# A change to a kernel

A Trainium2 kernel in raw Bass for eight cores. Each change is traced through the code before it is run; then its result is given, and at the end why.

## The inputs

From the reference program:

~~~python
kernel_name = 'mk_seq_postln_d1_jaxref_1024_22cbdc'
def setup_inputs(seed: int = 0):
    np.random.seed(seed)
    _w = jnp.asarray
    def _L0_attn_setup():
        import jax, jax.numpy as jnp
        import numpy as np
        DIM = 1024
        NUM_HEADS = 16
        NUM_GROUPS = 8
        def grouped_linear(x, w, b):
            B, N, Cin = x.shape
            G = w.shape[0]
            xg = x.reshape(B, N, G, Cin // G)
            out = jnp.einsum('bngi,gio->bngo', xg, w)
            out = out.reshape(B, N, -1)
            if b is not None:
                out = out + b
            return out
        key = jax.random.key(seed)
        k1, k2, k3, k4 = jax.random.split(key, 4)
        G = NUM_GROUPS
        x = jax.random.normal(k1, (2, 2048, DIM), dtype=jnp.float32)
        w_qkv = jax.random.normal(k2, (G, DIM // G, 3 * DIM // G), dtype=jnp.float32) * (DIM // G) ** (-0.5)
        w_proj = jax.random.normal(k3, (G, DIM // G, DIM // G), dtype=jnp.float32) * (DIM // G) ** (-0.5)
        b_proj = jax.random.normal(k4, (DIM,), dtype=jnp.float32) * 0.02
        return {'x': x, 'w_qkv': w_qkv, 'w_proj': w_proj, 'b_proj': b_proj}
    _L0_attn_in = _L0_attn_setup()
    def _L0_ffn_setup():
        import jax, jax.numpy as jnp
        import numpy as np
        HIDDEN = 1024
        INNER = 4096
        def _weight_quant(w):
            scale = 1.0 / jnp.clip(jnp.mean(jnp.abs(w)), 1e-05)
            wq = jnp.clip(jnp.round(w * scale), -1.0, 1.0) / scale
            return w + jax.lax.stop_gradient(wq - w)
        def _act_quant(x):
            scale = 127.0 / jnp.clip(jnp.max(jnp.abs(x), axis=-1, keepdims=True), 1e-05)
            xq = jnp.clip(jnp.round(x * scale), -128.0, 127.0) / scale
            return x + jax.lax.stop_gradient(xq - x)
        def _bitlinear(x, w):
            return jnp.einsum('bsi,oi->bso', _act_quant(x), _weight_quant(w))
        key = jax.random.key(seed)
        k0, k1, k2, k3 = jax.random.split(key, 4)
        x = jax.random.normal(k0, (4, 2048, HIDDEN), dtype=jnp.float32)
        w_gate = jax.random.normal(k1, (INNER, HIDDEN), dtype=jnp.float32) / np.sqrt(HIDDEN)
        w_up = jax.random.normal(k2, (INNER, HIDDEN), dtype=jnp.float32) / np.sqrt(HIDDEN)
        w_down = jax.random.normal(k3, (HIDDEN, INNER), dtype=jnp.float32) / np.sqrt(INNER)
        return {'x': x, 'w_gate': w_gate, 'w_up': w_up, 'w_down': w_down}
    _L0_ffn_in = _L0_ffn_setup()
    _d = {
        "L0_attn_x": _L0_attn_in["x"],
        "L0_attn_w_qkv": _L0_attn_in["w_qkv"],
        "L0_attn_w_proj": _L0_attn_in["w_proj"],
        "L0_attn_b_proj": _L0_attn_in["b_proj"],
        "L0_ffn_w_gate": _L0_ffn_in["w_gate"],
        "L0_ffn_w_up": _L0_ffn_in["w_up"],
        "L0_ffn_w_down": _L0_ffn_in["w_down"],
    }
    _x0 = _d["L0_attn_x"]
    _d["L0_attn_x"] = jax.random.normal(jax.random.fold_in(jax.random.key(seed), 1), (8, 2048, 1024), dtype=_x0.dtype)
    del _x0
    return _d
~~~

## The kernel

This version passes the check below. Parts that the changes do not touch are left out, as marked.

~~~python
import contextlib
from collections import deque
import numpy as np
import concourse.bass as bass
import concourse.mybir as mybir
from concourse.bass_utils import run_bass_kernel_spmd
F32 = mybir.dt.float32
BF16 = mybir.dt.bfloat16
FP16 = mybir.dt.float16
FP8 = mybir.dt.float8e4
I32 = mybir.dt.int32
I8 = mybir.dt.int8
# ... lines 13 to 17 left out
RND = 1536.0
BASE = 16512
LIMIT = 229344
NSTEP = 512
FIRST_SUM = 14
HALF = NSTEP // 2
PIECES = ((2, 0), (0, 0), (5, 0), (2, 1), (5, 1), (2, 2), (5, 2), (2, 3), (5, 3), (0, 1), (0, 2), (0, 3))
# ... lines 25 to 30 stand in the diff
    return P, qc, kc
class Schedule:
    def __init__(self):
        self.units = []
        self.place = {}
        self.counts = {}
        self.bank_user = {}
        self.slot_user = {}
        self.unit = 0
        self.now = 0
        self.step = 0
        self.later = []
# ... lines 43 to 45 left out
        self.bg = deque()
        self.bg_credit = 0.0
        self.pend = deque()
        self.d_done = 0
        self.pair_i = 0
        self.pairs = [(6, 7)]
        self.loaded = 0
        self.done_loads = set()
        self.slot_load = {}
        self.hold = True
# ... lines 56 to 61 stand in the diff
        self.slots_at_t0 = None
        self.slots_at_d0 = None
        self.make()
    def put(self, *unit):
        self.units.append(unit)
    def count(self, what, key, by=1):
        n = self.counts.get(what, 0)
        self.place[(what, key)] = n
        self.counts[what] = n + by
    def n(self, what, key):
        return self.place[(what, key)] + 1
    def take_bank(self, b, key):
        before = self.bank_user.get(b)
        self.bank_user[b] = key
        return 0 if before is None else self.n("evac", before)
    def weight_order(self):
        order = []
        xgroups = {0: 3, 8: 6, 16: 1, 26: 4, 36: 7}
        sums = [("sum", 1, k) for k in range(32)] + [("sum", 0, k) for k in range(22, 32)]
        ns = 0
        for n, (_, w, k) in enumerate(sums):
# ... lines 83 to 177 left out
        w, k, b, what = self.second.popleft()
# ... lines 179 to 183 left out
    def total(self, w, b):
        key = ("wtot", w)
        free = self.take_bank(b, key)
# ... lines 187 to 199 left out
        while (w, k) not in self.tern:
# ... lines 201 to 207 left out
    def run_later(self, force=False):
        again = True
        while again:
            again = False
            for n, (when, what, x) in enumerate(self.later):
                if force or when <= self.now:
                    self.later.pop(n)
                    if what == "mult":
                        self.count("mult", x)
                        self.put("mult", x)
                    elif self.gu_on:
                        self.totals.append(x)
                    else:
                        self.unit += 1
                        self.total(x, 6 + (self.unit - 1) % 2)
                    again = True
                    break
    def qkv(self, p, what, j):
        key = (p, what, j)
        b = 6 + self.unit % 2
        self.unit += 1
        free = self.take_bank(b, key)
# ... lines 230 to 241 left out
    def att_steps(self):
        i = self.step
        if i >= NSTEP:
            return
        for k in range(2):
            if i + 2 + k < NSTEP:
                self.put("st", i + 2 + k)
        if i >= HALF:
            self.count("pv", i)
            self.place[("pv", i + 1)] = self.place[("pv", i)]
            self.put("pv2", i)
            if i % 16 == 14:
                self.norm(i // 16)
        for k in range(2):
            self.now += 1
            if i < HALF:
                self.count("pv", i + k)
                self.put("pv1", i + k)
                if (i + k) % 16 == 15:
                    self.norm(i // 16)
            self.step += 1
            self.run_later()
            P, qc, kc = step_of(i + k)
            if qc == 0 and kc == 4 and 8 <= P + 1 < 16:
                self.put("pair", P + 1)
# ... lines 267 to 274 left out
    def bgstep(self, us):
        left = us + self.bg_credit
        while self.bg and left > 0:
            cost, *unit = self.bg.popleft()
            left -= cost
            kind, t = unit[0], unit[1]
            if kind == "ln0" or kind == "ln1":
                self.count("lnA", (kind, t), 1 if kind == "ln0" else LN_STATS + 1)
            elif kind == "x0":
                self.count("lnA", (kind, t))
            elif kind == "x1":
                self.count("lnA", (kind, t), 6)
            elif kind == "x2":
                self.count("lnA", (kind, t), 2)
            elif kind == "yn0" or kind == "yn1":
                self.count("lnB", (kind, t), 1 if kind == "yn0" else LN_STATS + 1)
            elif kind == "yn2":
                self.count("lnB", (kind, t))
            elif kind == "hmax":
# ... lines 294 to 303 stand in the diff
    def turn(self):
        while self.pend and self.pend[0][0] < self.d_done + 2:
            t, c = self.pend.popleft()
            self.put("hT", t, c)
            self.hT.add((t, c))
    def proj(self, t, hf):
        key = ("proj", t, hf)
        free = self.take_bank(6 + hf, key)
        self.count("proj", (t, hf))
# ... lines 313 to 316 left out
    def gu(self, t, oc, tick):
# ... lines 318 to 321 left out
        for w, b in ((0, gb), (1, ub)):
            key = ("gu", t, oc, w)
            free = self.take_bank(b, key)
            self.put("gu0", t, oc, w, b, free)
            tick(0.62)
            self.count("gu", (t, oc, w))
            self.count("evac", key)
            self.put("gu1", t, oc, w, b)
            if w == 1:
                self.bg.append((0.7, "hmax", t, oc))
# ... lines 332 to 339 stand in the diff
        self.put("sd", t)
        self.count("sd", t)
        for hf in range(2):
            key = ("down", t, hf)
            free = self.take_bank(pr[hf], key)
            for g in range(8):
                if g == 7:
                    self.count("down", (t, hf))
                    self.count("evac", key)
                self.put("down", t, hf, g, pr[hf], free)
                tick(1.1)
# ... lines 351 to 356 stand in the diff
        self.last_limit = [None] * 4
        self.last_abs = 32
        self.wgen = self.weight_units()
        for n, (g, j) in enumerate(PIECES):
            if n < 2:
                self.count("xcast_v", (g, j))
# ... lines 363 to 378 left out
        for i in range(0, 268, 2):
            P = i // 32
# ... lines 381 to 411 left out
        assert not todo
        while self.bg:
            self.bgstep(1.0)
# ... lines 415 to 428 stand in the diff
            acc[0] += rate
# ... lines 430 to 435 stand in the diff
            if not self.wdone:
                self.credit = min(self.credit + 0.8, 2.0)
                if self.credit > 0:
# ... lines 439 to 455 stand in the diff
                if t + 1 < 16:
                    self.put("xb", t + 1)
                    if t + 2 < 16 and (t + 2) // 8 == t // 8:
                        self.put("at", t + 2)
            elif kind == "GU":
                for oc in range(8):
                    self.need_weights(1, 8 * (oc // 2) + 7)
# ... lines 463 to 468 stand in the diff
                        self.need_weights(2, k)
                    self.slots_at_d0 = dict(self.slot_user)
                self.put("xp", t)
            else:
                while (t, 3) not in self.hT:
                    self.bgstep(1.0)
                self.down(t, tick)
        while self.bg:
# ... lines 477 to 480 left out
    def lacks(self, sem, n):
        if n <= self.value.get(sem.name, 0):
            return False
        self.value[sem.name] = n
        return True
class Signals:
    def __init__(self, ctx, nc):
        def one(name):
            return ctx.enter_context(nc.semaphore(name))
        def some(name, n):
# ... lines 491 to 503 stand in the diff
        self.kl, self.vl, self.ql = some("kl", 2), some("vl", 2), some("ql", 2)
        self.at = some("at", 2)
        self.xb, self.atl, self.xps, self.xqT = some("xb", 2), some("atl", 2), some("xps", 2), some("xqT", 2)
        self.hqT = [some(f"hqT{b}_", 4) for b in range(2)]
        self.y2l, self.yst = some("y2l", 2), some("yst", 2)
def build():
    nc = bass.Bass("TRN2", target_bir_lowering=False)
    ctx = contextlib.ExitStack()
    xT_d = nc.dram_tensor("xT", [8, 128, 2048], F32, kind="ExternalInput")
# ... lines 513 to 516 left out
    w_d = [nc.dram_tensor(n, [32, 128, 1024], F32, kind="ExternalInput")
# ... lines 518 to 524 left out
    off = [BASE]
    def alloc(name, shape, dtype, at=None):
        nbytes = mybir.dt.size(dtype)
        for d in shape[1:]:
            nbytes *= d
        nbytes = (nbytes + 31) // 32 * 32
        if at is None:
            at = off[0]
            off[0] = at + nbytes
        assert at + nbytes <= LIMIT, f"SBUF overflow: {name} {at + nbytes}"
        return nc.alloc_sbuf_tensor_at(name, list(shape), dtype, offset=at), at
    W_sb, W_o = [], []
    for n in ("wgq", "wuq", "wdq"):
        t_, wo = alloc(n, [128, 32, 1024], FP8)
# ... lines 539 to 547 stand in the diff
    AT = [alloc(f"AT{i}", [128, 7, 128], BF16)[0] for i in range(2)]
    blo, _ = alloc("blo", [128, 1024], BF16, at=off[0] - 3584)
    b3, _ = alloc("b3", [128, 1024], BF16)
    onesb, _ = alloc("onesb", [128, 128], BF16)
    wproj_sb, _ = alloc("wproj_sb", [128, 1024], BF16)
    XB = [alloc(f"XB{i}", [128, 1024], F32)[0] for i in range(2)]
    XQ, XQo = alloc("XQ", [128, 1024], BF16)
    XQh, _ = alloc("XQh", [128, 1024], FP16, at=XQo)
    G1 = [alloc(f"G1{i}", [128, 1024], I8)[0] for i in range(4)]
    xqT = []
    for i in range(2):
        t_, o_ = alloc(f"xqT{i}", [128, 8, 128], BF16)
        xqT.append(t_)
        if i == 0:
            QS, _ = alloc("QS", [128, 2, 1024], BF16, at=o_)
# ... lines 563 to 568 left out
    bmid, _ = alloc("bmid", [128, 1024], BF16, at=XQo)
    h_sb, hh_sb, h_o = [], [], []
# ... lines 571 to 575 left out
    wqkv_sb, _ = alloc("wqkv_sb", [128, 3072], BF16, at=h_o[0])
    hqT, hqT_o = [], []
    for i in range(2):
        t_, o_ = alloc(f"hqT{i}", [128, 32, 128], BF16)
        hqT.append(t_)
        hqT_o.append(o_)
    Y2, Y2_o = [], []
    for i in range(2):
# ... lines 584 to 589 stand in the diff
    RC = alloc("RC", [128, 16], F32)[0]
    RS = alloc("RS", [128, 16], F32)[0]
    ones, _ = alloc("ones", [128, 128], F32)
    asum, _ = alloc("asum", [128, 96], F32)
    wst, _ = alloc("wst", [128, 24], F32)
    lnA, _ = alloc("lnA", [128, 32], F32)
    lnB, _ = alloc("lnB", [128, 32], F32)
    tsc, _ = alloc("tsc", [128, 16], F32)
    csc, _ = alloc("csc", [128, 16], F32)
    sdc, _ = alloc("sdc", [128, 16], F32)
    hm, _ = alloc("hm", [128, 32], F32)
# ... lines 601 to 607 left out
    ps = ctx.enter_context(nc.psum_tensor("ps", [128, 4096], F32))
    def bank(i, n=1):
        return ps[:, 512 * i: 512 * (i + n)]
    S = Signals(ctx, nc)
# ... lines 612 to 617 left out
    def of_tile(t):
        return 16 * (t // 2 + 1)
    def stored(p):
        return 16 * (p // 2 + 1)
    def rows_stored(P):
        return 16 * (P + 1 - P // 8)
# ... lines 624 to 627 left out
    with nc.Block() as block:
        @block.sync
        def _(e):
# ... lines 631 to 635 left out
            def slot_free(user):
                if user is None:
                    return
                what, key = user
# ... lines 640 to 654 left out
                if what == "wmul_a" and w.lacks(S.wmul_a, v):
                    e.wait_ge(S.wmul_a, v)
                if what == "qkv" and w.lacks(S.qkv, v):
                    e.wait_ge(S.qkv, v)
            for kind, *a in units:
                if kind == "wload":
# ... lines 661 to 663 left out
                    src = xT_d[wi][:, 1024 * k:1024 * k + 1024] if o[0] == "x" else w_d[wi][k]
                    e.dma_start(stage[s][:, :], src).then_inc(S.stg[s], 16)
                elif kind == "xb":
                    t, = a
                    if t >= 2:
                        e.wait_ge(S.lnA, n("lnA", ("x2", t - 2)))
                        e.wait_ge(S.xps[t % 2], of_tile(t - 2))
# ... lines 671 to 681 left out
                        e.wait_ge(S.qst[0], stored(6))
                        e.wait_ge(S.qst[1], stored(7))
                    e.dma_start_transpose(xqT[t % 2][:, :, :], XQ[:, :]).then_inc(S.xqT[t % 2], 16)
# ... lines 685 to 692 stand in the diff
                        for s in ((6, 7), (2, 3))[b]:
                            slot_free(plan.slots_at_t0[s])
                    e.dma_start_transpose(hqT[b][:, 8 * c:8 * c + 8, :],
                                          h_sb[b][:, 1024 * c:1024 * c + 1024]).then_inc(S.hqT[b][c], 16)
                elif kind == "xp":
                    t, = a
                    b = t % 2
                    e.wait_ge(S.xps[b], of_tile(t))
                    if t < 2:
                        slot_free(plan.slots_at_d0[t])
                    else:
                        e.wait_ge(S.yst[b], of_tile(t - 2))
                    e.dma_start(Y2[b][:, :], xp_s[128 * t:128 * t + 128, :]).then_inc(S.y2l[b], 16)
                elif kind == "yn2":
                    t, = a
                    e.wait_ge(S.lnB, n("lnB", ("yn2", t)))
                    e.dma_start(y_d[128 * t:128 * t + 128, :], Y2[t % 2][:, :]).then_inc(S.yst[t % 2], 16)
            for b in range(2):
                e.wait_ge(S.yst[b], of_tile(14))
        @block.scalar
        def _(e):
# ... lines 714 to 716 left out
            for i, co in enumerate((1024, 0, 2048)):
                e.copy(wqkv_sb[:, co:co + 256], stage[6][:, 256 * i:256 * i + 256])._wait_ge(
                    S.w0[i], 16).then_inc(S.wcopy, 1)
            blocks = 0
            for kind, *a in units:
                if kind == "st":
                    i, = a
                    e.activation(P_sb[i % 4][:, :], bank(2 * (i % 2), 2), AF.Exp, bias=-C0,
                                 scale=0.125)._wait_ge(S.st, i + 1).then_inc(S.exp, 1)
                elif kind == "wsum" and a[0][1] == 2:
                    o, = a
                    _, _, k, s, _ = o
                    if w.lacks(S.tern, n("tern", (1, 31))):
                        e.wait_ge(S.tern, n("tern", (1, 31)))
# ... lines 731 to 735 left out
                elif kind == "wmul" and a[0][1] == 2:
                    o, b, _, limited, _ = a
                    _, wi, k, s, loaded = o
                    if limited is not None and w.lacks(S.tern, n("tern", limited)):
                        e.wait_ge(S.tern, n("tern", limited))
                    if w.lacks(S.wstat, 5):
                        e.wait_ge(S.wstat, 5)
                    i = e.activation(G1[b][:, :], stage[s][:, :], AF.Identity, bias=0.0, scale=wst[:, 18:19])
# ... lines 744 to 749 stand in the diff
                    blocks += 1
                    if w.lacks(S.lnA, n("lnA", ("x1", t)) + 3):
                        e.wait_ge(S.lnA, n("lnA", ("x1", t)) + 3)
                    if blocks > 2:
                        before = divmod(8 * t + oc - 2, 8)
                        e.wait_ge(S.evac, n("evac", ("gu", *before, 1)))
                    e.activation(T_sb[j][:, :], bank(b), AF.Tanh, bias=0.0, scale=tsc[:, t:t + 1])._wait_ge(
                        S.gu, n("gu", (t, oc, 0))).then_inc(S.tanh, 1)
        @block.vector
        def _(e):
# ... lines 760 to 764 left out
            def rsqrt(ln, var, out, s, v):
                x, y, a = ln[:, var:var + 1], ln[:, out:out + 1], ln[:, out + 1:out + 2]
                xi, yi, ai = x.bitcast(I32), y.bitcast(I32), a.bitcast(I32)
                e.tensor_scalar(x, x, EPS, None, ALU.add)._wait_ge(s, v).then_inc(s, 1)
                e.tensor_scalar(ai, xi, 1, None, ALU.arith_shift_right)._wait_ge(s, v + 1).then_inc(s, 1)
                e.tensor_scalar(yi, ai, -1, 0x5F3759DF, ALU.mult, ALU.add)._wait_ge(s, v + 2).then_inc(s, 1)
                for r in range(3):
                    u = v + 3 + 3 * r
                    e.tensor_scalar(a, y, y, x, ALU.mult, ALU.mult)._wait_ge(s, u).then_inc(s, 1)
                    e.tensor_scalar(a, a, -0.5, 1.5, ALU.mult, ALU.add)._wait_ge(s, u + 1).then_inc(s, 1)
                    e.tensor_scalar(y, y, a, None, ALU.mult)._wait_ge(s, u + 2).then_inc(s, 1)
            blocks = 0
            for kind, *a in units:
                if kind == "qkv":
                    p, what, j, b, _ = a
                    buf = p % 2
                    if what == "v":
                        if p >= 2:
                            if w.lacks(S.pv, n("pv", 32 * (p - 2) + 31)):
                                e.wait_ge(S.pv, n("pv", 32 * (p - 2) + 31))
# ... lines 785 to 802 left out
                    e.tensor_copy(dst, bank(b))._wait_ge(S.qkv, n("qkv", (p, what, j))).then_inc(S.evac, 1)
                elif kind == "bias":
                    e.memset(b3[:, :], 0.0).then_inc(S.bias, 1)
                    e.wait_ge(S.bias0, 16)
                    e.tensor_copy(b3[0:1, :], bf[0:1, :])._wait_ge(S.bias, 1).then_inc(S.bias, 1)
                    e.tensor_tensor(bf[0:1, :], bf[0:1, :], b3[0:1, :], ALU.subtract)._wait_ge(
                        S.bias, 2).then_inc(S.bias, 1)
                    e.tensor_copy(bmid[0:1, :], bf[0:1, :])._wait_ge(S.bias, 3).then_inc(S.bias, 1)
# ... lines 811 to 905 left out
                elif kind == "proj":
                    t, hf, _ = a
                    b = t % 2
                    sl = slice(512 * hf, 512 * hf + 512)
# ... lines 910 to 946 left out
                elif kind == "x2":
                    t, = a
                    v = n("lnA", ("x2", t))
                    if t >= 1:
                        e.wait_ge(S.xqT[(t - 1) % 2], of_tile(t - 1))
                    e.tensor_scalar(XQh[:, :], XB[t % 2][:, :], lnA[:, 19:20], RND, ALU.mult, ALU.add)._wait_ge(
                        S.lnA, n("lnA", ("x1", t)) + 5).then_inc(S.lnA, 1)
                    e.tensor_scalar(XQ[:, :], XQh[:, :], -RND, None, ALU.add)._wait_ge(S.lnA, v).then_inc(S.lnA, 1)
                elif kind == "gu1":
                    t, oc, wi, b = a
                    T = T_sb[blocks % 2]
                    if wi == 0:
                        e.scalar_tensor_tensor(T[:, :], T[:, :], 1.0, bank(b), ALU.add, ALU.mult)._wait_ge(
                            S.tanh, blocks + 1).then_inc(S.evac, 1)
# ... lines 961 to 963 left out
                    if oc == 0 and t >= 2:
                        for c in range(4):
                            e.wait_ge(S.hqT[hb][c], of_tile(t - 2))
                    if oc == 0 and t == 0:
                        e.wait_ge(S.qkv, qkv_all)
                    if oc == 0 and t == 1:
                        for s in (4, 5):
                            what, key = plan.slots_at_t0[s]
                            if what == "wmul_p":
                                e.wait_ge(S.wmul_p, n("wmul_p", key))
                            else:
                                e.wait_ge(S.wmul_v, n("wmul_v", key))
                    if w.lacks(S.evac, n("evac", ("gu", t, oc, 0))):
                        e.wait_ge(S.evac, n("evac", ("gu", t, oc, 0)))
                    e.scalar_tensor_tensor(h_sb[hb][:, 512 * oc:512 * oc + 512], bank(b), csc[:, t:t + 1], T[:, :],
                                           ALU.mult, ALU.mult)._wait_ge(
                        S.gu, n("gu", (t, oc, 1))).then_inc(S.evac, 1)
                elif kind == "hmax":
                    t, oc = a
                    c = 8 * (t % 2) + oc
                    e.tensor_reduce(hm[:, c:c + 1], h_sb[t % 2][:, 512 * oc:512 * oc + 512], AX.X, ALU.max,
                                    apply_absolute_value=True)._wait_ge(
                        S.evac, n("evac", ("gu", t, oc, 1))).then_inc(S.hmax, 1)
                elif kind == "hscale":
# ... lines 988 to 990 left out
                    e.tensor_reduce(hm[:, 16:17], hm[:, c:c + 8], AX.X, ALU.max)._wait_ge(
                        S.hmax, n("hmax", (t, 7))).then_inc(S.hs, 1)
                    e.tensor_scalar(sdc[:, t:t + 1], hm[:, 16:17], 1e-5, None, ALU.max)._wait_ge(
                        S.hs, v).then_inc(S.hs, 1)
                    e.reciprocal(hm[:, 18:19], sdc[:, t:t + 1])._wait_ge(S.hs, v + 1).then_inc(S.hs, 1)
                    e.tensor_scalar(hm[:, 19:20], hm[:, 18:19], 127.0, None, ALU.mult)._wait_ge(
                        S.hs, v + 2).then_inc(S.hs, 1)
                elif kind == "hquant":
                    t, c = a
                    b = t % 2
                    v = n("hq", (t, c))
                    sl = slice(1024 * c, 1024 * c + 1024)
                    i = e.tensor_scalar(hh_sb[b][:, sl], h_sb[b][:, sl], hm[:, 19:20], RND, ALU.mult, ALU.add)
                    if w.lacks(S.hs, n("hs", t) + 3):
                        i._wait_ge(S.hs, n("hs", t) + 3)
# ... lines 1006 to 1011 stand in the diff
                        e.wait_ge(S.wstat, 6)
                    e.tensor_scalar(sdc[:, t:t + 1], sdc[:, t:t + 1], wst[:, 20:21], None, ALU.mult).then_inc(S.sd, 1)
                elif kind == "down" and a[2] == 7:
                    t, hf, _, b, _ = a
                    Y = Y2[t % 2]
                    sl = slice(512 * hf, 512 * hf + 512)
                    if hf == 0:
                        e.wait_ge(S.sd, n("sd", t))
                        e.wait_ge(S.y2l[t % 2], of_tile(t))
                    e.scalar_tensor_tensor(Y[:, sl], bank(b), sdc[:, t:t + 1], Y[:, sl], ALU.mult, ALU.add)._wait_ge(
                        S.down, n("down", (t, hf))).then_inc(S.evac, 1)
                elif kind == "yn0":
                    t, = a
                    e.bn_stats(lnB[:, 0:6], Y2[t % 2][:, 0:512])._wait_ge(
                        S.evac, n("evac", ("down", t, 0))).then_inc(S.lnB, 1)
                elif kind == "yn1":
                    t, = a
                    v = n("lnB", ("yn1", t))
                    e.bn_stats(lnB[:, 6:12], Y2[t % 2][:, 512:1024])._wait_ge(
                        S.evac, n("evac", ("down", t, 1))).then_inc(S.lnB, 1)
                    e.bn_aggr(lnB[:, 12:14], lnB[:, 0:12])._wait_ge(S.lnB, v).then_inc(S.lnB, 1)
                    rsqrt(lnB, 13, 14, S.lnB, v + 1)
                elif kind == "yn2":
                    t, = a
                    Y = Y2[t % 2]
                    e.tensor_scalar(Y[:, :], Y[:, :], lnB[:, 12:13], lnB[:, 14:15], ALU.subtract, ALU.mult)._wait_ge(
                        S.lnB, n("lnB", ("yn1", t)) + LN_STATS).then_inc(S.lnB, 1)
        @block.tensor
        def _(e):
# ... lines 1041 to 1049 left out
            def bank_free(v):
                if w.lacks(S.evac, v):
                    e.wait_ge(S.evac, v)
            for kind, *a in units:
                if kind == "qkv":
                    p, what, j, b, free = a
# ... lines 1056 to 1073 left out
                elif kind == "st":
# ... lines 1075 to 1092 left out
                    for h in range(2):
                        lo = 64 * h
# ... lines 1095 to 1126 left out
                elif kind == "pv2":
# ... lines 1128 to 1151 left out
                    m.then_inc(S.pv, 1)
                elif kind == "wtot":
                    wi, b, free = a
# ... lines 1155 to 1160 left out
                elif kind == "proj":
                    t, hf, free = a
                    b, bk = t % 2, 6 + hf
# ... lines 1164 to 1167 left out
                    if w.lacks(S.atl[b], of_tile(t)):
                        e.wait_ge(S.atl[b], of_tile(t))
# ... lines 1170 to 1175 left out
                    for j in range(4):
                        g = 4 * hf + j
                        src = AT[b][:, g, :] if g < 7 else AO7[:, 128 * (t % 8):128 * (t % 8) + 128]
# ... lines 1179 to 1181 left out
                elif kind == "gu0" or kind == "gu1":
                    t, oc, wi, b = a[:4]
                    half = int(kind == "gu1")
                    q, ol = divmod(oc, 2)
                    if half == 0:
                        if w.lacks(S.xqT[t % 2], of_tile(t)):
                            e.wait_ge(S.xqT[t % 2], of_tile(t))
                        bank_free(a[4])
                    for ic in range(4 * half, 4 * half + 4):
                        if w.lacks(S.tern, n("tern", (wi, 8 * q + ic))):
                            e.wait_ge(S.tern, n("tern", (wi, 8 * q + ic)))
                        m = e.matmul(bank(b), xqT[t % 2][:, ic, :],
                                     W_sb[wi][:, 8 * q + ic, 512 * ol:512 * ol + 512],
# ... lines 1195 to 1204 stand in the diff
                        if w.lacks(S.tern, n("tern", (2, jc))):
                            e.wait_ge(S.tern, n("tern", (2, jc)))
                        m = e.matmul(bank(b), hqT[t % 2][:, jc, :], W_sb[2][:, jc, 512 * hf:512 * hf + 512],
                                     start=(jc == 0), stop=(jc == 31))
                    if g == 7:
                        m.then_inc(S.down, 1)
        @block.gpsimd
        def _(e):
# ... lines 1213 to 1220 left out
            for i, (lo, hi) in enumerate(((256, 1024), (1280, 2048), (2304, 3072))):
                e.dma_start(wqkv_sb[:, lo:hi], wqkv_d[:, lo:hi]).then_inc(S.w1[i], 16)
            e.dma_start(wproj_sb[:, :], wproj_d[:, :]).then_inc(S.wproj, 16)
            for kind, *a in units:
                if kind == "bias":
                    e.wait_ge(S.bias, 6)
                    e.dma_start(b3[1:2, :], bmid[0:1, :]).then_inc(S.bias1, 16)
                    e.dma_start(b3[2:3, :], blo[0:1, :]).then_inc(S.bias1, 16)
                elif kind == "qkv" and a[2] == 3:
                    p, what = a[:2]
                    buf = p % 2
                    e.wait_ge(S.evac, n("evac", (p, what, 3)))
                    if what == "k":
                        e.dma_start(k_s[p], K_sb[buf][:, :]).then_inc(S.kst[buf], 16)
                    elif what == "v":
                        e.dma_start(v_s[p], V_sb[buf][:, :, :].rearrange("p k c -> p (k c)")).then_inc(S.vst[buf], 16)
                    else:
                        e.dma_start(q_s[p], QS[:, buf, :]).then_inc(S.qst[buf], 16)
                elif kind == "pair":
                    P, = a
# ... lines 1241 to 1244 left out
                    e.dma_start(K_sb[buf][:, :], k_s[p]).then_inc(S.kl[buf], 16)
                    if w.lacks(S.qst[buf], stored(p)):
                        e.wait_ge(S.qst[buf], stored(p))
                    e.dma_start(Q_sb[buf][:, :], q_s[p]).then_inc(S.ql[buf], 16)
                    e.wait_ge(S.pv, n("pv", 32 * (P - 2) + 31))
                    if w.lacks(S.vst[buf], stored(P - 2 if P < 10 else p)):
                        e.wait_ge(S.vst[buf], stored(P - 2 if P < 10 else p))
                    e.dma_start(V_sb[buf][:, :, :].rearrange("p k c -> p (k c)"), v_s[p]).then_inc(S.vl[buf], 16)
# ... lines 1253 to 1257 left out
                elif kind == "wmul" and not a[2] and a[0][1] < 2:
                    o, b, _, limited, _ = a
                    _, wi, k, s, loaded = o
                    if limited is not None and w.lacks(S.tern, n("tern", limited)):
                        e.wait_ge(S.tern, n("tern", limited))
                    if w.lacks(S.wstat, 2):
                        e.wait_ge(S.wstat, 2)
                    i = e.tensor_scalar(G1[b][:, :], stage[s][:, :], wst[:, 8 * wi + 2:8 * wi + 3], 1.0,
                                        ALU.mult, ALU.mult)
# ... lines 1267 to 1272 stand in the diff
                    p, qg, b = P % 8, 2 * (P // 8) + qc, u % 2
                    v = n("norm", u) + (NORM_A if u < 16 else NORM_B) - 1
                    if p == 7:
# ... lines 1276 to 1281 left out
                    if before >= 0:
                        e.wait_ge(S.at[qc], rows_stored(before))
# ... lines 1284 to 1286 left out
                    e.dma_start(at_s[4 * qg:4 * qg + 4, :, p, :].rearrange("t r q -> r t q"),
                                AO[b][:, :].rearrange("r (t q) -> r t q", t=4)).then_inc(S.at[qc], 16)
                elif kind == "at":
# ... lines 1290 to 1294 left out
                    if w.lacks(S.at[qg % 2], rows_stored(6 + 8 * (qg // 2))):
                        e.wait_ge(S.at[qg % 2], rows_stored(6 + 8 * (qg // 2)))
# ... lines 1297 to 1320 left out
~~~

## The check

Each version is built for the chip and then run in the instruction-level simulator with its race detector on. The run must end, and the outputs must be finite and agree with the reference within bounds. A version can fail by a data race, a semaphore race, a deadlock, NaN or inf, wrong values, a read of memory that it has not written, or a refusal by the build. The simulator fills memory that was never written with NaN and refuses most reads of bytes that still belong to an earlier tile. The race detector takes semaphore waits and drains, with what follows from them, as order. Queue order serves between TensorE's matmuls and transposes, except in the row-tile case below; on another engine it does not order a compute instruction's write after an earlier compute instruction's read, whatever the distance. It also counts as data races, when nothing orders them, two engines on one PSUM bank and 32-partition quadrant, reads included; two matmuls from different row tiles of one tiling mode into one bank and quadrant; and two Pool instructions in which different Q7 cores both read or both write the same 16 partitions, the cores being counted from each operand's start partition. A wait on an engine's compute instruction covers its earlier compute instructions. Most reads of SBUF or PSUM bytes last written under another tensor's name are refused, padding included.

## Change 1, to the kernel above

~~~diff
--- before.py
+++ after.py
@@ -25,6 +25,22 @@
 LN_STATS = 13
 LN_QUANT = 9
 NORM_A, NORM_B = 4, 9
+PRODUCTS = {
+    "P1": (("ry", 0, 0),),
+    "P5": (("y", 1, 1), ("y", 0, 1)),
+    "P6": (("r",), ("ry", 0, 1)),
+    "P3": (("y", 0, 1),),
+    "P7": (("r",), ("ry", 1, 1), ("ry", 1, 0)),
+    "P2": (("y", 0, 0),),
+    "P4": (("y", 1, 0),),
+}
+RELEASE = {"P1": ("P1", 0), "P5": ("P5", 1), "P6": ("P6", 0), "P3": ("P3", 0), "P7": ("P7", 0), "P2": ("P2", 0),
+           "P4": ("P4", 0)}
+COMBINED = {"P5": 1, "P6": 2, "P7": 3, "P4": 4}
+SUMMED = {"P7": 0, "P5": 1, "P6": 2, "P3": 3}
+LAST = {(0, 0): ("P2", 0), (0, 1): ("P3", 0), (1, 0): ("P4", 0), (1, 1): ("P7", 1)}
+BEHIND = {("P6", 0): ("P1", 0), ("P6", 1): ("P6", 0), ("P3", 0): ("P6", 1), ("P7", 0): ("P6", 1), ("P7", 1): ("P7", 0),
+          ("P2", 0): ("P1", 0), ("P4", 0): ("P7", 2)}
 def step_of(i):
     P, r = divmod(i, 32)
     qc, kc = divmod(r, 16)
@@ -56,6 +72,7 @@
         self.stat = set()
         self.tern = set()
         self.hT = set()
+        self.sums = set()
         self.second = deque()
         self.g1_n = 0
         self.wdone = False
@@ -294,10 +311,17 @@
                 self.count("hmax", (t, unit[2]))
             elif kind == "hscale":
                 self.count("hs", t, 4)
+            elif kind == "hq0":
+                self.count("hqa", (t, unit[2]))
+            elif kind == "hq1":
+                self.count("hq", (t, unit[2]))
             elif kind == "hquant":
                 self.count("hq", (t, unit[2]), 2)
+            elif kind == "ds":
+                self.count("ds", (t, unit[2]))
+                self.sums.add((t, unit[2]))
             self.put(*unit)
-            if kind == "hquant":
+            if kind == "hquant" or kind == "hq1":
                 self.pend.append((t, unit[2]))
                 self.turn()
         self.bg_credit = min(0.0, left)
@@ -332,8 +356,12 @@
             tick(0.62)
         if oc == 7:
             self.bg.append((1.0, "hscale", t))
-            for c in range(4):
-                self.bg.append((0.75, "hquant", t, c))
+            if t < 8:
+                for c in range(4):
+                    self.bg.append((0.75, "hquant", t, c))
+            else:
+                self.bg.extend(((0.1, "hq0", t, 0), (0.1, "hq0", t, 1), (0.65, "hq1", t, 0), (0.1, "hq0", t, 2),
+                                (0.65, "hq1", t, 1), (0.1, "hq0", t, 3), (0.65, "hq1", t, 2), (0.65, "hq1", t, 3)))
     def down(self, t, tick):
         pr = self.pairs[self.pair_i % len(self.pairs)]
         self.pair_i += 1
@@ -351,6 +379,34 @@
         self.d_done = t + 1
         self.turn()
         self.bg.extend(((0.62, "yn0", t), (2.6, "yn1", t), (0.8, "yn2", t)))
+    def down_pair(self, t, tick):
+        banks = [b for k in range(4) for b in self.pairs[(self.pair_i + k) % 4]]
+        self.pair_i += 4
+        for k in range(2):
+            self.put("sd", t + k)
+            self.count("sd", t + k)
+        for bk, p in zip(banks, PRODUCTS):
+            key = ("dd", t, *RELEASE[p])
+            free = self.take_bank(bk, key)
+            for g in range(4):
+                if g == 3:
+                    self.count("dd", (t, p))
+                    if p == "P1":
+                        self.count("rc", t)
+                    for i in range(len(PRODUCTS[p])):
+                        self.count("evac", ("dd", t, p, i))
+                self.put("dd", t, p, g, bk, free)
+                tick(1.1)
+            if p == "P2" or p == "P4":
+                k = int(p == "P4")
+                for hf in range(2):
+                    self.place[("evac", ("down", t + k, hf))] = self.place[("evac", ("dd", t, *LAST[(k, hf)]))]
+                self.bg.extend(((0.62, "yn0", t + k), (2.6, "yn1", t + k), (0.8, "yn2", t + k)))
+        self.d_done = t + 2
+        self.turn()
+    def combine(self, i):
+        self.count("tm", i)
+        self.put("tm", i)
     def make(self):
         self.order = self.weight_order()
         self.loads = [o for o in self.order if len(o) == 5 and o[4]]
@@ -415,14 +471,14 @@
         self.gu_on = True
         seq = [("P", 1), ("GU", 0), ("P", 2), ("GU", 1), ("P", 3), ("GU", 2), ("P", 4), ("GU", 3)]
         seq += [("X", 0), ("D", 0), ("X", 1), ("D", 1)]
-        for t in range(4, 7):
+        for t in range(4, 6):
             seq += [("P", t + 1), ("GU", t), ("X", t - 2), ("D", t - 2)]
-        seq += [("GU", 7), ("X", 5), ("D", 5), ("X", 6), ("D", 6), ("P", 8), ("X", 7), ("D", 7)]
+        seq += [("P", 7), ("GU", 6), ("GU", 7), ("E", 0), ("X", 4), ("D", 4), ("P", 8), ("X", 5), ("D", 5)]
         seq += [("P", 9), ("GU", 8)]
-        for t in range(9, 15):
-            seq += [("P", t + 1), ("GU", t), ("X", t - 1), ("D", t - 1)]
-        seq += [("GU", 15), ("X", 14), ("D", 14), ("X", 15), ("D", 15)]
-        n_q = 7 * 2 + 8 * 32 + 6 * 16
+        for t in (6, 8, 10):
+            seq += [("P", t + 4), ("GU", t + 3), ("X", t), ("X", t + 1), ("DD", t), ("P", t + 5), ("GU", t + 4)]
+        seq += [("X", 12), ("X", 13), ("DD", 12), ("GU", 15), ("X", 14), ("D", 14), ("X", 15), ("D", 15)]
+        n_q = 7 * 2 + 8 * 32 + 4 * 16
         rate = (NSTEP - self.step) / (n_q - 4.0)
         acc = [0.0]
         def tick(us):
@@ -430,6 +486,8 @@
             if acc[0] >= 2.0 and self.step < NSTEP:
                 acc[0] -= 2.0
                 self.att_steps()
+            if self.step >= 484 and "tm" not in self.counts:
+                self.combine(0)
             if self.step >= NSTEP:
                 self.now += 1
                 self.run_later()
@@ -439,17 +497,18 @@
                     self.weight_step()
             self.bgstep(us)
         for kind, t in seq:
-            if kind == "P":
+            if kind == "E":
+                while self.step < NSTEP:
+                    self.att_steps()
+                while self.later:
+                    self.run_later(force=True)
+                while self.bg:
+                    self.bgstep(1.0)
+                self.put("at", 8)
+                self.put("at", 9)
+            elif kind == "P":
                 if t == 8:
-                    while self.step < NSTEP:
-                        self.att_steps()
-                    while self.later:
-                        self.run_later(force=True)
-                    while self.bg:
-                        self.bgstep(1.0)
                     self.pairs = [(6, 7), (0, 1), (2, 3), (4, 5)]
-                    self.put("at", 8)
-                    self.put("at", 9)
                 for hf in range(2):
                     self.proj(t, hf)
                     tick(0.3)
@@ -463,6 +522,17 @@
                     if t == 0 and oc == 7:
                         self.slots_at_t0 = dict(self.slot_user)
                     self.gu(t, oc, tick)
+                    if t == 8 and oc < 3:
+                        self.combine(oc + 1)
+                    if t in (9, 11, 13, 14) and oc == 3:
+                        for i in range(4):
+                            self.bg.append((1.2, "ds", t - 3 if t < 14 else 12, i))
+            elif kind == "DD":
+                while (t, 3) not in self.sums:
+                    self.bgstep(1.0)
+                self.down_pair(t, tick)
+                if t == 12:
+                    self.combine(4)
             elif kind == "X":
                 if t == 0:
                     for k in range(32):
@@ -491,13 +561,16 @@
             return [one(f"{name}{i}") for i in range(n)]
         self.qkv, self.st, self.pv, self.acc = one("qkv"), one("st"), one("pv"), one("acc")
         self.wtot, self.proj, self.gu, self.down = one("wtot"), one("proj"), one("gu"), one("down")
+        self.dd = one("dd")
         self.wcopy, self.exp, self.tanh, self.wabs = one("wcopy"), one("exp"), one("tanh"), one("wabs")
-        self.wmul_a = one("wmul_a")
+        self.wmul_a, self.hqa = one("wmul_a"), one("hqa")
+        self.rc = one("rc")
         self.xcast_v, self.bias, self.wsum, self.wred = one("xcast_v"), one("bias"), one("wsum"), one("wred")
         self.wstat, self.wmul_v, self.tern, self.evac = one("wstat"), one("wmul_v"), one("tern"), one("evac")
         self.norm, self.lnA, self.lnB, self.hmax = one("norm"), one("lnA"), one("lnB"), one("hmax")
-        self.hs, self.hq, self.sd = one("hs"), one("hq"), one("sd")
+        self.hs, self.hq, self.sd, self.ds = one("hs"), one("hq"), one("sd"), one("ds")
         self.ones, self.xcast, self.wmul_p, self.mult = one("ones"), one("xcast"), one("wmul_p"), one("mult")
+        self.tm = one("tm")
         self.w0, self.x0, self.w1, self.stg = some("w0_", 3), some("x0_", 12), some("w1_", 3), some("stg", 30)
         self.bias0, self.bias1, self.wproj = one("bias0"), one("bias1"), one("wproj")
         self.kst, self.vst, self.qst = some("kst", 2), some("vst", 2), some("qst", 2)
@@ -539,9 +612,16 @@
         W_sb.append(t_)
         W_o.append(wo)
     xT_sb, _ = alloc("xT_sb", [128, 8, 2048], BF16, at=wo)
-    K_sb = [alloc(f"K{i}", [128, 2048], BF16)[0] for i in range(2)]
-    V_sb = [alloc(f"V{i}", [128, 16, 128], BF16)[0] for i in range(2)]
-    Q_sb = [alloc(f"Q{i}", [128, 1024], BF16)[0] for i in range(2)]
+    T1, T1_o = alloc("T1", [128, 16, 512], FP8, at=off[0])
+    T2, _ = alloc("T2", [128, 16, 512], FP8, at=T1_o + 8192)
+    T4, _ = alloc("T4", [128, 16, 512], FP8, at=T1_o + 16384)
+    S2, _ = alloc("S2", [128, 16, 128], FP16, at=T1_o + 24576)
+    R, _ = alloc("R", [128, 512], F32, at=T1_o + 28672)
+    K_sb, V_sb, Q_sb = [], [], []
+    for i in range(2):
+        K_sb.append(alloc(f"K{i}", [128, 2048], BF16)[0])
+        V_sb.append(alloc(f"V{i}", [128, 16, 128], BF16)[0])
+        Q_sb.append(alloc(f"Q{i}", [128, 1024], BF16)[0])
     P_sb = [alloc(f"P{i}", [128, 1024], BF16)[0] for i in range(4)]
     AO = [alloc(f"AO{i}", [128, 512], BF16)[0] for i in range(2)]
     AO7 = alloc("AO7", [128, 1024], BF16)[0]
@@ -584,6 +664,8 @@
         t_, o_ = alloc(f"Y2{i}", [128, 1024], F32)
         Y2.append(t_)
         Y2_o.append(o_)
+    S3, S3_o = alloc("S3", [128, 16, 128], BF16, at=off[0])
+    S4, _ = alloc("S4", [128, 16, 128], FP16, at=S3_o + 4096)
     U_sb = [alloc(f"U{i}", [128, 512], F32)[0] for i in range(2)]
     RB = alloc("RB", [128, 512], F32)[0]
     DT = alloc("DT", [128, 512], F32)[0]
@@ -685,8 +767,12 @@
                 elif kind == "hT":
                     t, c = a
                     b = t % 2
-                    e.wait_ge(S.hq, n("hq", (t, c)) + 1)
-                    if t >= 2:
+                    e.wait_ge(S.hq, n("hq", (t, c)) + int(t < 8))
+                    if t >= 8:
+                        v = n("dd", (t - 2 - b, "P4"))
+                        if w.lacks(S.dd, v):
+                            e.wait_ge(S.dd, v)
+                    elif t >= 2:
                         if w.lacks(S.down, n("down", (t - 2, 1))):
                             e.wait_ge(S.down, n("down", (t - 2, 1)))
                     else:
@@ -744,6 +830,22 @@
                     if loaded:
                         i._wait_ge(S.stg[s], loads(o))
                     i.then_inc(S.wmul_a, 1)
+                elif kind == "dd" and a[1] == "P1" and a[2] == 3:
+                    t, _, _, b, _ = a
+                    if t == 6:
+                        for k in range(2):
+                            e.wait_ge(S.at[k], rows_stored(14))
+                    else:
+                        e.wait_ge(S.evac, n("evac", ("dd", t - 2, "P7", 2)))
+                    e.copy(R[:, :], bank(b))._wait_ge(S.dd, n("dd", (t, "P1"))).then_inc(S.rc, 1)
+                elif kind == "hq0":
+                    t, c = a
+                    b = t % 2
+                    sl = slice(1024 * c, 1024 * c + 1024)
+                    i = e.activation(hh_sb[b][:, sl], h_sb[b][:, sl], AF.Identity, bias=RND, scale=hm[:, 19:20])
+                    if w.lacks(S.hs, n("hs", t) + 3):
+                        i._wait_ge(S.hs, n("hs", t) + 3)
+                    i.then_inc(S.hqa, 1)
                 elif kind == "gu1" and a[2] == 0:
                     t, oc, _, b = a
                     j = blocks % 2
@@ -1006,6 +1108,56 @@
                     i.then_inc(S.hq, 1)
                     e.tensor_scalar(h_sb[b][:, sl], hh_sb[b][:, sl], -RND, None, ALU.add)._wait_ge(
                         S.hq, v).then_inc(S.hq, 1)
+                elif kind == "hq1":
+                    t, c = a
+                    sl = slice(1024 * c, 1024 * c + 1024)
+                    e.tensor_scalar(h_sb[t % 2][:, sl], hh_sb[t % 2][:, sl], -RND, None, ALU.add)._wait_ge(
+                        S.hqa, n("hqa", (t, c))).then_inc(S.hq, 1)
+                elif kind == "ds":
+                    t, i = a
+                    lo, hi = slice(0, 16), slice(16, 32)
+                    if i == 0:
+                        if w.lacks(S.mult, n("mult", 31)):
+                            e.wait_ge(S.mult, n("mult", 31))
+                        for b in range(2):
+                            for c in range(2):
+                                e.wait_ge(S.hqT[b][c], of_tile(t))
+                        e.tensor_tensor(S3[:, :, :], hqT[0][:, lo, :], hqT[1][:, lo, :], ALU.subtract).then_inc(S.ds, 1)
+                    elif i == 1:
+                        for c in range(2, 4):
+                            e.wait_ge(S.hqT[1][c], of_tile(t))
+                        e.tensor_tensor(hqT[1][:, lo, :], hqT[1][:, lo, :], hqT[1][:, hi, :], ALU.add)._wait_ge(
+                            S.ds, n("ds", (t, 0))).then_inc(S.ds, 1)
+                    elif i == 2:
+                        e.tensor_tensor(S2[:, :, :], hqT[1][:, lo, :], hqT[0][:, lo, :], ALU.subtract)._wait_ge(
+                            S.ds, n("ds", (t, 1))).then_inc(S.ds, 1)
+                    else:
+                        for c in range(2, 4):
+                            e.wait_ge(S.hqT[0][c], of_tile(t))
+                        e.tensor_tensor(S4[:, :, :], hqT[0][:, hi, :], S2[:, :, :], ALU.subtract)._wait_ge(
+                            S.ds, n("ds", (t, 2))).then_inc(S.ds, 1)
+                elif kind == "dd" and a[2] == 3:
+                    t, p, _, b, _ = a
+                    for i, (what, *x) in enumerate(PRODUCTS[p]):
+                        if (p, i) in BEHIND:
+                            e.wait_ge(S.evac, n("evac", ("dd", t, *BEHIND[(p, i)])))
+                        if what != "r":
+                            k, hf = x
+                            Y, sl = Y2[k], slice(512 * hf, 512 * hf + 512)
+                            if w.lacks(S.sd, n("sd", t + k)):
+                                e.wait_ge(S.sd, n("sd", t + k))
+                            if w.lacks(S.y2l[k], of_tile(t)):
+                                e.wait_ge(S.y2l[k], of_tile(t))
+                            src = bank(b) if what == "y" else R[:, :]
+                            step = e.scalar_tensor_tensor(Y[:, sl], src, sdc[:, t + k:t + k + 1], Y[:, sl],
+                                                          ALU.mult, ALU.add)
+                        else:
+                            step = e.tensor_tensor(R[:, :], bank(b), R[:, :], ALU.add)
+                        if p == "P1":
+                            step._wait_ge(S.rc, n("rc", t))
+                        elif i == 0:
+                            step._wait_ge(S.dd, n("dd", (t, p)))
+                        step.then_inc(S.evac, 1)
                 elif kind == "sd":
                     t, = a
                     if w.lacks(S.wstat, 6):
@@ -1195,10 +1347,44 @@
                                      start=(ic == 0), stop=(ic == 7))
                     if half == 1:
                         m.then_inc(S.gu, 1)
+                elif kind == "dd":
+                    t, p, g, b, free = a
+                    if g == 0:
+                        bank_free(free)
+                        if p in COMBINED and w.lacks(S.tm, COMBINED[p]):
+                            e.wait_ge(S.tm, COMBINED[p])
+                    Wd = W_sb[2]
+                    for jc in range(4 * g, 4 * g + 4):
+                        hi = 16 + jc
+                        need = None
+                        if p == "P1":
+                            lhs, rhs, need = hqT[0][:, jc, :], Wd[:, jc, 0:512], (0, jc // 8)
+                        elif p == "P2":
+                            lhs, rhs, need = hqT[0][:, hi, :], Wd[:, hi, 0:512], (0, hi // 8)
+                        elif p == "P3":
+                            lhs, rhs = S4[:, jc, :], Wd[:, hi, 512:1024]
+                        elif p == "P4":
+                            lhs, rhs, need = hqT[1][:, hi, :], T4[:, jc, :], (1, hi // 8)
+                        elif p == "P5":
+                            lhs, rhs = hqT[1][:, jc, :], T1[:, jc, :]
+                        elif p == "P6":
+                            lhs, rhs = S2[:, jc, :], T2[:, jc, :]
+                        else:
+                            lhs, rhs = S3[:, jc, :], Wd[:, jc, 512:1024]
+                        if need is not None:
+                            if w.lacks(S.hqT[need[0]][need[1]], of_tile(t)):
+                                e.wait_ge(S.hqT[need[0]][need[1]], of_tile(t))
+                        elif w.lacks(S.ds, n("ds", (t, SUMMED[p]))):
+                            e.wait_ge(S.ds, n("ds", (t, SUMMED[p])))
+                        m = e.matmul(bank(b), lhs, rhs, start=(jc == 0), stop=(jc == 15))
+                    if g == 3:
+                        m.then_inc(S.dd, 1)
                 elif kind == "down":
                     t, hf, g, b, free = a
                     if g == 0:
                         bank_free(free)
+                        if t >= 14 and w.lacks(S.tm, n("tm", 4)):
+                            e.wait_ge(S.tm, n("tm", 4))
                     for jc in range(4 * g, 4 * g + 4):
                         if w.lacks(S.hqT[t % 2][jc // 8], of_tile(t)):
                             e.wait_ge(S.hqT[t % 2][jc // 8], of_tile(t))
@@ -1267,6 +1453,27 @@
                     if loaded:
                         i._wait_ge(S.stg[s], loads(o))
                     i.then_inc(S.wmul_p, 1)
+                elif kind == "tm":
+                    i, = a
+                    Wd = W_sb[2]
+                    b11, b12 = Wd[:, 0:16, 0:512], Wd[:, 0:16, 512:1024]
+                    b21, b22 = Wd[:, 16:32, 0:512], Wd[:, 16:32, 512:1024]
+                    if i == 0:
+                        e.wait_ge(S.pv, n("pv", 32 * 14 + 31))
+                        e.wait_ge(S.tern, max(n("tern", (2, k)) for k in range(32)))
+                        e.tensor_tensor(T1[:, :, :], b12, b11, ALU.subtract, saturate=False).then_inc(S.tm, 1)
+                    elif i == 1:
+                        e.wait_ge(S.pv, n("pv", NSTEP - 1))
+                        e.tensor_tensor(T2[:, :, :], b22, T1[:, :, :], ALU.subtract, saturate=False)._wait_ge(S.tm, 1).then_inc(S.tm, 1)
+                    elif i == 2:
+                        e.wait_ge(S.tm, 1)
+                        e.tensor_tensor(b12, b22, b12, ALU.subtract, saturate=False)._wait_ge(
+                            S.down, n("down", (5, 1))).then_inc(S.tm, 1)
+                    elif i == 3:
+                        e.tensor_tensor(T4[:, :, :], b21, T2[:, :, :], ALU.subtract, saturate=False)._wait_ge(S.tm, 2).then_inc(S.tm, 1)
+                    else:
+                        e.tensor_tensor(b12, b22, b12, ALU.subtract, saturate=False)._wait_ge(
+                            S.dd, n("dd", (12, "P7"))).then_inc(S.tm, 1)
                 elif kind == "mult":
                     u, = a
                     P, qc = divmod(u, 2)
~~~

### Trace

1. Hunks, in order.
 - Tables: seven products, their PSUM evacuations, the order among them.
 - `bgstep`, `gu`: tiles 8 and up replace `hquant` by `hq0` (ACT) and `hq1` (DVE); new unit `ds`.
 - `down_pair`, `combine`: seven banks per tile pair; `tm` units.
 - Sequence: D4 and D5 move behind GU7; DD pairs 6, 8, 10, 12; D14 and D15 stay plain.
 - Semaphores: `dd`, `hqa`, `rc`, `ds`, `tm`.
 - Memory: T1, T2, T4, S2, R over K/V/Q/P/AO; S3, S4 over U/RB/DT.
 - Engines: sync `hT` waits; ACT copy to R and `hq0`; DVE `hq1`, `ds`, `dd`; PE `dd`; Pool `tm`.

2. Algebra. With A rows as tiles and columns as K halves: S1=A21+A22 (in place in `hqT[1]` lo), S2=S1-A11, S3=A11-A21, S4=A12-S2. T1=b12-b11, T2=b22-T1, T3=b22-b12 (in place), T4=b21-T2.
 - C11=P1+P2: `ry 0,0`, then P2 `y 0,0`.
 - C12=P1+P6+P5+P3: P5 `y 0,1`, P6 `ry 0,1`, P3 `y 0,1`.
 - C22=P1+P6+P7+P5: P5 `y 1,1`, P7 `ry 1,1`.
 - C21=P1+P6+P7+P4 with T4 of flipped sign, added: `ry 1,0` and P4. All four agree with Winograd's form.

3. Precision. Are the sums exact? Integers reach about 127, so S1 and S3 reach 254, exact in bf16; S2 reaches 381 and S4 508, exact in FP16. T values lie within ±4, exact in FP8. PSUM sums stay below 508·3·2048, about 3.1 million, under 2^24. Per-tile scales `sdc` apply only to final rows, so mixing integers of two tiles is sound.

4. Space, in bytes from T1_o. K0 0-4096, V0 -8192, Q0 -10240, K1 -14336, V1 -18432, Q1 -20480, P0..P3 -28672, AO0/AO1 -30720, AO7 after. T1 covers K0,V0; T2 Q0,K1 and part of V1; T4 the rest of V1, Q1,P0,P1; S2 P2,P3; R exactly AO0,AO1. AO7 is untouched, which matters as proj reads it to tile 15. S3 covers U0,U1 and S4 covers RB,DT exactly; `off[0]` does not grow.

5. T1 against attention. `tm` 0 waits `n("pv", 32 * 14 + 31)`, step 479, the last of pair 14 on buffer 0; pair 15 uses buffer 1. It is put at step 484 or later, so the PV unit is ahead of it. Tern for matrix 2 was required at X0. `tm` 1 waits pv 511, which covers Q0, K1, V1, and later in Pool order T4 over Q1 and P0, P1.

6. Is b12 overwritten too early? `tm` 2 waits `n("down", (5, 1))`, the last plain reader before the pairs, and `S.tm` 1, which covers `tm` 0's read. P7 waits tm 3. `tm` 4 forms b22-(b22-b12)=b12 after dd(12,P7), whose PE wait on tm 3 also orders the read after the write. D14 waits `n("tm", 4)`=5. P5, P6, P4 wait 1, 2, 4, matching T1, T2, T4. `tm` 3 waits tm 2 for T2.

7. R. For t=6 ACT waits `S.at[k]` at rows_stored(14)=16·(15-1)=224, that is fourteen stores per half, all AO stores. Later it waits evac of ("P7", 2), the last R reader of the former pair. Within a pair: P1 reads R behind `rc`; P6,0 rewrites it behind P1,0; P6,1 behind P6,0; P7,0 behind P6,1; P7,1 behind P7,0; P7,2 only reads, after that wait. Y chains: P3 behind P6,1, P2 behind P1,0, P4 behind P7,2, and P5's Y1/Y0 writes precede the waited items on DVE. Closed.

8. PSUM. Banks come from four pairs, eight distinct, seven used. P1's release key is DVE `ry`, which waited `rc`, hence the ACT copy of the bank. P5's key is its second read. P6 and P7 read the bank only at item 0, their key. Each matmul group has `start` at jc 0 in its own bank. The switch of `pairs` remains at P8, after E drained attention; D5 then takes a new pair. If the index also advances per GU block, 69 mod 4 gives banks 0,1, whose exp readers PE waited for before PV; GU8 waits xqT(8), which follows the last norm on DVE.

9. `ds`. For t=6, item 0 waits mult 31 and chunks 0,1 of both tiles; mult waited on norm, and norm on the last attention, so P2,P3 and U are released as far as the printed lines show. Lines that might use U, RB or DT outside norm are left out. Items 1, 2, 3 wait ds of the item before, covering the in-place write and the S2 chain, and the remaining chunks. Reuse for t=8: hT(8) waits dd(6,"P4"), PE then has finished S2, S3, S4, and DVE waits on those transposes. PE waits `SUMMED` 0..3 for S3, S1, S2, S4: right.

10. `hq0`/`hq1`. ACT waits `n("hs", t) + 3`, so hm[:,19] and all hmax reads are done. `hq1` waits `hqa` of its chunk and counts one, hence `int(t < 8)` in `hT`. hm[:,19] of the next tile is rewritten after `hq1`(t,3), which waited on all four ACT reads. Is `bias=RND` accepted? The passing line uses `bias=-C0`, a non-zero number too; whether the builder needs a registered constant is not shown here.

11. Deadlock. GU6 and GU7 now precede D4: GU7 waits hT(5), which needs d_done 4, set by D3, ahead. GU8 waits hT(6), put after D4; GU9 hT(7), after D5. GU10 waits hT(8) after DD6; GU12 hT(10) after DD8; GU14 hT(12) after DD10. `ds` comes in GU9, 11, 13, 14 for 6, 8, 10, 12, and DD loops until (t,3) is in `sums`. X14 waits yst of tile 12: its yn units are appended in DD12 and GU15 gives eight blocks of about 2.48 of background against roughly 8 for the yn units, so yn2 is ahead on sync. E puts at 8 and 9 after P7, so AT[1] has its reader issued.

12. Legality. Pool operands are all SBUF, start at partition 0 and keep the same core split. Each DVE pair of inputs starts in quadrant 0. FP16 stationary with FP8 moving is not ruled out by the Trainium skill's TensorE page, which does not state the mix. `saturate=False` on a Pool `tensor_tensor` is a builder argument not shown elsewhere.

13. Weighing. No race, cycle or wrong sum appears in the printed lines. The riskiest access is the in-place T3 over b12, closed by `S.down, n("down", (5, 1))` and P7's `S.tm` wait; next is R over AO, closed by rows_stored(14). The remaining doubt is build acceptance of `bias=RND` and `saturate`, and left-out users of U, RB, DT. The forecast is a pass.

Verdict before the run: it passes the check (chance of passing: 77 in 100).

### Result

The version passed the check.

## Why change 1 passed

A near version failed with a data race:

~~~text
PsumBankConflict: PSUM bank conflict (core 0): DVE READ(ps) and the earlier Activation READ(ps) both use PSUM bank 2, partitions 0-31, and nothing orders them: the earlier instruction is Activation instruction #669 and engine DVE is only synchronized with Activation instructions through #667.
Prior Instruction I-1639 : ACT TensorCopy wait:S[dd]>=1 out=[dt.float32@R_51_set:[[512, 128], [1, 512]]] in=[dt.float32@ps_set+1024:[[4096, 128], [1, 512]]]  update:S[rc]++1
[cut]
~~~

From that version to this one:

~~~diff
--- before.py
+++ after.py
@@ -27,5 +27,5 @@
 NORM_A, NORM_B = 4, 9
 PRODUCTS = {
-    "P1": (("y", 0, 0),),
+    "P1": (("ry", 0, 0),),
     "P5": (("y", 1, 1), ("y", 0, 1)),
     "P6": (("r",), ("ry", 0, 1)),
@@ -35,10 +35,10 @@
     "P4": (("y", 1, 0),),
 }
-RELEASE = {"P1": ("P6", 0), "P5": ("P5", 1), "P6": ("P6", 0), "P3": ("P3", 0), "P7": ("P7", 0), "P2": ("P2", 0),
+RELEASE = {"P1": ("P1", 0), "P5": ("P5", 1), "P6": ("P6", 0), "P3": ("P3", 0), "P7": ("P7", 0), "P2": ("P2", 0),
            "P4": ("P4", 0)}
 COMBINED = {"P5": 1, "P6": 2, "P7": 3, "P4": 4}
 SUMMED = {"P7": 0, "P5": 1, "P6": 2, "P3": 3}
 LAST = {(0, 0): ("P2", 0), (0, 1): ("P3", 0), (1, 0): ("P4", 0), (1, 1): ("P7", 1)}
-BEHIND = {("P6", 1): ("P6", 0), ("P3", 0): ("P6", 1), ("P7", 0): ("P6", 1), ("P7", 1): ("P7", 0),
+BEHIND = {("P6", 0): ("P1", 0), ("P6", 1): ("P6", 0), ("P3", 0): ("P6", 1), ("P7", 0): ("P6", 1), ("P7", 1): ("P7", 0),
           ("P2", 0): ("P1", 0), ("P4", 0): ("P7", 2)}
 def step_of(i):
@@ -768,5 +768,5 @@
                     t, c = a
                     b = t % 2
-                    e.wait_ge(S.hq, n("hq", (t, c)) + 1)
+                    e.wait_ge(S.hq, n("hq", (t, c)) + int(t < 8))
                     if t >= 8:
                         v = n("dd", (t - 2 - b, "P4"))
@@ -1153,8 +1153,8 @@
                                                           ALU.mult, ALU.add)
                         else:
-                            if w.lacks(S.rc, n("rc", t)):
-                                e.wait_ge(S.rc, n("rc", t))
                             step = e.tensor_tensor(R[:, :], bank(b), R[:, :], ALU.add)
-                        if i == 0:
+                        if p == "P1":
+                            step._wait_ge(S.rc, n("rc", t))
+                        elif i == 0:
                             step._wait_ge(S.dd, n("dd", (t, p)))
                         step.then_inc(S.evac, 1)
~~~

The delicate place is P1's bank. Two engines deal with it after `dd`: ACT runs `e.copy(R[:, :], bank(b))`, and DVE must add P1 into `Y2[0]`. In this version `PRODUCTS["P1"]` is `("ry", 0, 0)`, so DVE reads `R`, not PSUM, and `step._wait_ge(S.rc, n("rc", t))` starts that read only after the ACT copy has finished. ACT is then the only reader of the bank, and the release key `("P1", 0)` is an evac that follows `rc`. `BEHIND[("P6", 0)] = ("P1", 0)` keeps P6's overwrite of `R` behind P1's read of it.

The near version had `("y", 0, 0)`: DVE read `bank(b)` directly, waiting for the bank only on `dd`, while the ACT copy waited on the same `S[dd]>=1`. The message shows that copy, I-1639, out to `R`, and a DVE read of bank 2 that nothing orders after it; the DVE instruction is not printed, likely P1's `scalar_tensor_tensor`. Its `rc` wait stood only in the `r` branch, so it came later.

The deciding rule is in the check's text and in the Trainium skill's page on PSUM: two engines on one bank and quadrant collide, reads against reads included.

The trace in hindsight. The forecast was right. Step 8 decided it: "P1's release key is DVE `ry`, which waited `rc`", with step 7's R chain.

Step 8's "banks 0,1, whose exp readers PE waited for before PV" rests on a condition about `pair_i` and on left-out PV waits; step 9 leans on left-out users of U, RB and DT. Step 11's background estimate for X14 is not a full count. Step 1's "D4 and D5 move behind GU7" is false for D5: the old sequence already had `("GU", 7), ("X", 5), ("D", 5)`, so only D4 moves behind GU7, while D5 moves behind P8.

Step 12 says "FP16 stationary with FP8 moving" only; P5 and P4 pair BF16 with FP8, as plain down does, and P6 and P3, with S2 and S4 in FP16, are the FP16 with FP8 cases, so the phrase holds.

The pass settles, for the build and simulator, the doubts about `bias=RND`, `saturate=False` and the FP16 with FP8 product. Chip behaviour of these: not run.

To carry over. When one engine copies a PSUM bank to SBUF and another engine needs the same product, check that the second engine reads the copy behind the copy's semaphore, or is ordered against the bank read; two reads of one bank collide as well.
